# A change to a kernel

A Trainium2 kernel in raw Bass. Each change is traced through the code before it is run; then its result is given, and at the end why.

## The inputs

From the reference program:

~~~python
kernel_name = 'mk_lm_tower_d1_tok_ids256_r4_f9e41c'
~~~

The reference program's inputs, by name, type and shape:

~~~text
x: int32 [16, 128]
fside_BS_continuous_positions: float32 [16, 128]
L0_tok_emb: float32 [64, 64]
L0_tok_locality_shapes: float32 [64, 4]
L0_tok_w1: float32 [128, 64, 7]
L0_tok_b1: float32 [128]
L0_tok_w2: float32 [64, 128, 5]
L0_tok_b2: float32 [64]
L0_tok_w3: float32 [1, 64, 3]
L0_tok_b3: float32 [1]
L0_tok_multiscale_widths: float32 [4]
L0_tok_scale_weights: float32 [4]
L0_attn_log_lambda_real: float32 [64]
L0_attn_lambda_imag: float32 [64]
L0_attn_log_dt: float32 [64]
L0_attn_B: float32 [64, 64]
L0_attn_C_real: float32 [64, 64]
L0_attn_C_imag: float32 [64, 64]
L0_ffn_W1: float32 [64, 256]
L0_ffn_b1: float32 [256]
L0_ffn_Wg: float32 [256, 8]
L0_ffn_bg: float32 [8]
L0_ffn_Wd: float32 [8, 256, 64]
L0_ffn_bd: float32 [8, 64]
~~~

## The kernel

This version passes the check below. Parts that the changes do not touch are left out, as marked.

~~~python
from contextlib import ExitStack
import concourse.bass as bass
import numpy as np
from concourse import mybir
ALU = mybir.AluOpType
ACT = mybir.ActivationFunctionType
F32 = mybir.dt.float32
BF16 = mybir.dt.bfloat16
F32R = mybir.dt.float32r
I32 = mybir.dt.int32
P = 128
NB = 16
G = 4
GB = NB // G
T = GB * P
D = 64
V = 64
NL = 4
NS = 4
C1 = 128
K1, K2, K3 = 7, 5, 3
HID = 256
KH = HID // P
NE = 8
PADX = P + 6
PADH = P + 4
TURN = 2.0 ** 26
TURN_MASK = 0x3FFFFFC
PI_BELOW = 3.1415925
EPS = 1e-5
ROUND = 1.5 * 2.0 ** 23
def columns(*parts):
    at, out = 0, {}
    for name, width in parts:
        out[name] = slice(at, at + width)
        at += width
    return out, at
SMALL, NSMALL = columns(
# ... lines 39 to 41 left out
STATE, NSTATE = columns(("B", 2 * P), ("C_re", D), ("C_im", D), ("W1", HID), ("Wg", KH * NE))
def repeat(ap, axis, n):
    ap = ap.unsqueeze(axis)
    shape = list(ap.shape)
    shape[axis] = n
    return ap.broadcast_to(shape)
def tower(nc, x, positions, small, w1, w2, state, wd, bd, out):
    ctx = ExitStack()
    with ctx:
        def sb(name, shape, dt=F32):
            return ctx.enter_context(nc.sbuf_tensor(name, shape, dt))
        def sem(name):
            return ctx.enter_context(nc.semaphore(name))
        pair = [ctx.enter_context(nc.psum_tensor(f"pair{i}", [P, 2, T], F32)) for i in range(2)]
        bank = [pair[i // 2][:, i % 2, :] for i in range(4)]
        bank += [ctx.enter_context(nc.psum_tensor(f"bank{i}", [P, T], F32))[:, :] for i in range(4, 6)]
        state_bank, layer_bank = bank[4], bank[5]
        hid_pair = ctx.enter_context(nc.psum_tensor("hid_pair", [P, 2, T], F32))
# ... lines 60 to 62 left out
        sm = sb("sm", [P, NSMALL])
# ... lines 64 to 70 left out
        def col(name):
            return sm[:, SMALL[name]]
        identity = sm[:, SMALL["shift"].start + 1:SMALL["shift"].start + 1 + P]
        def shift(k):
            return sm[:, SMALL["shift"].start + k:SMALL["shift"].start + k + P]
# ... lines 76 to 100 left out
        picked = sb("picked", [P, G, GB, D])
        wave = sb("wave", [P, G, NS * T])
        angle = sb("angle", [P, G, NS * T], I32)
        bell = sb("bell", [P, G, NS * T])
        bdr = [bell[0:96, G - 1, k * NE * D:(k + 1) * NE * D] for k in (1, 2)]
        basis = sb("basis", [P, G, T])
        neg_pi = sb("neg_pi", [P, 1])
# ... lines 108 to 121 left out
        W = GB * D
        def spent_rows(k):
            return spent[:, :, k * W:(k + 1) * W].rearrange("p g (b d) -> p g b d", b=GB)
        normed = [spent_rows(0), spent_rows(1)]
        xT, x2T = (spent[:, :, k * W:(k + 1) * W].rearrange("p g (b t) -> p g b t", b=2) for k in (2, 3))
        scaled, result = spent_rows(4), spent_rows(5)
        H = bell[:, :, 0:KH * T].rearrange("p g (k t) -> p g k t", k=KH)
        neg_C_im = sb("neg_C_im", [P, D])
        spar = sb("spar", [P, 32])
        powers = sb("powers", [P, 2, P + 1])
        ptmp = sb("ptmp", [P, 4, P])
        drive_tab = sb("drive_tab", [P, P])
        turn_tab = sb("turn_tab", [P, 2, P])
        decay = sb("decay", [P, GB, P])
        logits = sb("logits", [P, G, GB, NE])
        top = sb("top", [P, G, GB])
        below = sb("below", [P, G, GB, NE])
        chosen = sb("chosen", [P, G, GB, NE], I32)
        expl = sb("expl", [P, G, GB, NE])
        denom = sb("denom", [P, G, GB])
        prob = sb("prob", [P, G, GB])
        with ExitStack() as early:
            def early_sb(name, shape, dt=F32):
                return early.enter_context(nc.sbuf_tensor(name, shape, dt))
            onehot = early_sb("onehot", [P, NB, PADX], F32R)
            onehot_b = early_sb("onehot_b", [V, NB, P], BF16)
            w1p = [early_sb(f"w1p{i}", [P, 4, C1], F32R) for i in range(2)]
            h1 = early_sb("h1", [P, NB, PADH])
            h2 = early_sb("h2", [P, G // 2, GB, P])
        wd_high, wd_low = (sb(f"wd_{n}", [P, KH, NE * D], F32R) for n in ("high", "low"))
        H_high, H_low = (sb(f"H_{n}", [P, 2, KH, T], F32R) for n in ("high", "low"))
        ld = {n: sem(f"ld_{n}") for n in ("x", "pos", "small", "w1", "w2", "state", "wd", "bd")}
        stored = sem("stored")
        dve_chain, pool_chain = sem("dve_chain"), sem("pool_chain")
        s_pad = sem("s_pad")
        s_cst = sem("s_cst")
        s_emb_split = sem("s_emb_split")
        s_onehot = sem("s_onehot")
        s_w1_part = sem("s_w1_part")
        s_bd_part, s_bd_left = sem("s_bd_part"), sem("s_bd_left")
        s_dist, s_picked0 = sem("s_dist"), sem("s_picked0")
        s_copied = [sem("s_copied0"), sem("s_copied1")]
        s_bd_split = sem("s_bd_split")
        s_shapes_mm, s_shapes, s_emb_mm = sem("s_shapes_mm"), sem("s_shapes"), sem("s_emb_mm")
        s_conv1, s_h1 = sem("s_conv1"), sem("s_h1")
        s_conv2, s_h2 = sem("s_conv2"), sem("s_h2")
        s_taps_mm, s_taps = sem("s_taps_mm"), sem("s_taps")
        s_ctx_mm, s_ctx = sem("s_ctx_mm"), sem("s_ctx")
        s_amp_exp, s_negb3 = sem("s_amp_exp"), sem("s_negb3")
        s_gain, s_amps = sem("s_gain"), sem("s_amps")
        s_phase, s_ampden = sem("s_phase"), sem("s_ampden")
        s_z, s_z_pool, s_angle = sem("s_z"), sem("s_z_pool"), sem("s_angle")
        s_square, s_square_pool, s_bell, s_cos = sem("s_square"), sem("s_square_pool"), sem("s_bell"), sem("s_cos")
        s_prod, s_basis, s_basis_pool = sem("s_prod"), sem("s_basis"), sem("s_basis_pool")
        s_sexp, s_spar_neg = sem("s_sexp"), sem("s_spar_neg")
        s_neg_C = sem("s_neg_C")
        s_tables = sem("s_tables")
        s_field, s_ha = sem("s_field"), sem("s_ha")
        s_mv = [sem("s_mv0"), sem("s_mv1")]
        s_rstd = [sem("s_rstd0"), sem("s_rstd1")]
        s_normed = [sem("s_normed0"), sem("s_normed1")]
        s_turn = [sem("s_turn0"), sem("s_turn1")]
        s_xT = [sem("s_xT0"), sem("s_xT1")]
        s_v, s_drive = sem("s_v"), sem("s_drive")
        s_turned = sem("s_turned")
        s_y, s_hb = sem("s_y"), sem("s_hb")
        s_wd_split, s_H_split = sem("s_wd_split"), sem("s_H_split")
        s_hid, s_H = sem("s_hid"), sem("s_H")
        s_logit, s_lread, s_below = sem("s_logit"), sem("s_lread"), sem("s_below")
        s_expl, s_prob = sem("s_expl"), sem("s_prob")
        s_exp_mm = [sem("s_exp_mm0"), sem("s_exp_mm1")]
        s_last_mm, s_last_copied = sem("s_last_mm"), sem("s_last_copied")
        s_result, s_last = sem("s_result"), sem("s_last")
        scale_pairs = [slice(k * T, (k + 2) * T) for k in range(0, NS, 2)]
        def widths_away(engine, g):
            return engine.tensor_tensor(
                wave[:, g, :].rearrange("p (s t) -> p s t", s=NS),
                repeat(dist[:, g * GB:(g + 1) * GB, :].rearrange("p b t -> p (b t)"), 1, NS),
                repeat(inv_width[:, g, :, :].rearrange("p s b -> p (s b)"), 2, P), ALU.mult)
        def z_is_there(engine, g):
            if g < G - 1:
                engine.wait_ge(s_z, g + 1)
            else:
                engine.wait_ge(s_z_pool, 1)
        block = ctx.enter_context(nc.Block())
        @block.sync
        def _(sp):
            sp.dma_start(sm[:, :], small).then_inc(ld["small"], 16)
            for half in range(2):
                rows = slice(half * V, half * V + V)
                sp.dma_start(bytes_pad[rows, :, 3 - half:3 - half + P], repeat(x, 0, V)).then_inc(ld["x"], 16)
            sp.dma_start(posb[:, :, :], repeat(positions, 0, P)).then_inc(ld["pos"], 16)
            sp.dma_start(w2_sb[:, :, :], w2).then_inc(ld["w2"], 16)
            sp.dma_start(st_sb[:, :], state).then_inc(ld["state"], 16)
            sp.dma_start(wd_sb[:, :, :], wd).then_inc(ld["wd"], 16)
            for g in range(G):
                if g < G - 1:
                    sp.wait_ge(s_result, g + 1)
                else:
                    sp.wait_ge(s_last, GB)
                sp.dma_start(out[g * GB:(g + 1) * GB].rearrange("b p d -> p b d"),
                             result[:, g]).then_inc(stored, 16)
            sp.wait_ge(stored, 16 * G)
        @block.gpsimd
        def _(pool):
            count = [0]
            def link(ins):
                count[0] += 1
                ins.then_inc(pool_chain, 1)
                pool.wait_ge(pool_chain, count[0])
            for half in range(2):
                rows = slice(half * V, half * V + V)
                for cols in (slice(0, 3 - half), slice(3 - half + P, PADX)):
                    pool.memset(bytes_pad[rows, :, cols], -1).then_inc(s_pad, 1)
                    pool.wait_ge(s_pad, 1 + 2 * half + (cols.start > 0))
            pool.memset(neg_pi[:, :], -PI_BELOW)
            pool.memset(h1[:, :, 0:2], 0.0)
            pool.memset(h1[:, :, 2 + P:], 0.0)
            pool.memset(ones[:, :], 1.0).then_inc(s_cst, 1)
            pool.memset(picked[:, :, :, :], 0.0).then_inc(s_picked0, 1)
            link(pool.memset(decay[:, :, :], 1.0))
            pool.memset(decay[:, :, 0:1], 0.0)
            link(pool.memset(minus_half[:, :], -0.5))
            slot = iter(range(32))
            def new():
                k = next(slot)
                return spar[:, k:k + 1]
            lam, dt = new(), new()
            pool.wait_ge(s_sexp, 2)
            dtc, hr, hi = new(), new(), new()
            link(pool.tensor_scalar(dtc, dt, 0.005, 0.1, ALU.max, ALU.min))
            link(pool.tensor_tensor(hr, dtc, lam, ALU.mult))
            link(pool.tensor_scalar(hr, hr, -0.5, None, ALU.mult))
            link(pool.tensor_tensor(hi, dtc, col("im"), ALU.mult))
            link(pool.tensor_scalar(hi, hi, 0.5, None, ALU.mult))
            low, high, hi2, d2, n2, inv = new(), new(), new(), new(), new(), new()
            link(pool.tensor_scalar(low, hr, -1.0, 1.0, ALU.mult, ALU.add))
            link(pool.tensor_scalar(high, hr, 1.0, None, ALU.add))
            link(pool.tensor_tensor(hi2, hi, hi, ALU.mult))
            link(pool.tensor_tensor(d2, low, low, ALU.mult))
# ... lines 262 to 267 left out
            link(pool.tensor_tensor(rho2, n2, inv, ALU.mult))
            link(pool.tensor_scalar(zero, rho2, 1e-30, None, ALU.is_lt))
            link(pool.tensor_scalar(rho, rho2, 1e-30, None, ALU.max))
            link(pool.tensor_tensor(irho, rho, minus_half[:, 0:1], ALU.pow))
            link(pool.tensor_tensor(rho, rho2, irho, ALU.mult))
# ... lines 273 to 285 left out
            while m < P:
# ... lines 287 to 293 left out
                m *= 2
            pool.wait_ge(s_dist, 1)
            widths_away(pool, G - 1).then_inc(s_z_pool, 1)
            pool.wait_ge(s_z, 3)
# ... lines 298 to 306 left out
            link(pool.tensor_tensor(t0, b_re, col("half1"), ALU.mult))
            link(pool.tensor_tensor(mix_s, mix_s, t0, ALU.subtract))
            cos_t, sin_t = powers[:, 0, 0:P], powers[:, 1, 0:P]
            link(pool.tensor_scalar(ptmp[:, 0, :], cos_t, mix_c, None, ALU.mult))
            link(pool.tensor_scalar(ptmp[:, 1, :], sin_t, mix_s, None, ALU.mult))
            link(pool.tensor_tensor(drive_tab[:, :], ptmp[:, 0, :], ptmp[:, 1, :], ALU.add))
            def last_tables():
                link(pool.tensor_scalar(ptmp[:, 0, :], cos_t, col("half0"), None, ALU.mult))
                link(pool.tensor_scalar(ptmp[:, 1, :], sin_t, col("half1"), None, ALU.mult))
                link(pool.tensor_tensor(turn_tab[:, 0, :], ptmp[:, 0, :], ptmp[:, 1, :], ALU.subtract))
                link(pool.tensor_scalar(ptmp[:, 2, :], sin_t, col("half0"), None, ALU.mult))
                link(pool.tensor_scalar(ptmp[:, 3, :], cos_t, col("half1"), None, ALU.mult))
                link(pool.tensor_tensor(turn_tab[:, 1, :], ptmp[:, 2, :], ptmp[:, 3, :], ALU.add))
                pool.tensor_scalar(decay[:, :, :], decay[:, :, :], rho, None, ALU.mult).then_inc(s_tables, 1)
            def sum_scales(g):
                pool.wait_ge(s_prod, NS * (g + 1))
                w = bell[:, g, :].rearrange("p (s t) -> p s t", s=NS)
                link(pool.tensor_tensor(w[:, 0:2, :], w[:, 0:2, :], w[:, 2:4, :], ALU.add))
                pool.tensor_tensor(basis[:, g, :], w[:, 0, :], w[:, 1, :], ALU.add).then_inc(s_basis_pool, 1)
            def inv_std(n, g):
                pool.wait_ge(s_mv[n], g + 1)
                link(pool.tensor_scalar(var_eps[:, n, g, :], mean_var[:, n, g, :, 1], EPS, None, ALU.add))
                pool.tensor_scalar(negated[:, n, g, :], mean_var[:, n, g, :, 0], -1.0, None, ALU.mult)
                link(pool.tensor_tensor(rstd[:, n, g, :], var_eps[:, n, g, :], minus_half[:, 0:GB], ALU.pow))
                pool.tensor_tensor(offset[:, n, g, :], negated[:, n, g, :], rstd[:, n, g, :],
                                   ALU.mult).then_inc(s_rstd[n], 1)
            def finish(g):
                if g == 0:
                    pool.wait_ge(s_prob, 1)
                for h in range(2):
                    pool.wait_ge(s_copied[h], NE * (g + 1))
                link(pool.tensor_tensor(
                    scaled[:, g].rearrange("p (b h) d -> p b h d", h=2),
                    picked[:, g].rearrange("p (b h) d -> p b h d", h=2),
                    repeat(prob[:, g].rearrange("p (h b) -> p b h", h=2), 3, D), ALU.mult))
                pool.tensor_tensor(result[:, g], scaled[:, g], h_b[:, g], ALU.add).then_inc(s_result, 1)
            last_tables()
            inv_std(0, 0)
            inv_std(0, 1)
            sum_scales(2)
            inv_std(1, 0)
            sum_scales(3)
            inv_std(0, 2)
# ... lines 350 to 356 left out
        def _(act):
# ... lines 358 to 363 left out
            act.wait_ge(ld["bd"], 16)
            act.copy(bdh[0][:], bd_sb[:]).then_inc(s_bd_part, 1)
            act.wait_ge(s_bd_left, 1)
            act.copy(bdh[1][:], bdr[0]).then_inc(s_bd_part, 1)
            act.wait_ge(s_shapes_mm, 1)
            act.copy(shapes[:, :, :].rearrange("p b c -> p (b c)"), bank[4][:, 0:NB * NL]).then_inc(s_shapes, 1)
            act.wait_ge(s_shapes, 1)
            act.activation(amp_exp[:, :], shapes[:, :, 2], ACT.Exp, scale=-1.0).then_inc(s_amp_exp, 1)
            act.wait_ge(ld["state"], 16)
            act.activation(neg_C_im[:, :], st_sb[:, STATE["C_im"]], ACT.Copy, scale=-1.0).then_inc(s_neg_C, 1)
            act.wait_ge(s_bd_left, 2)
            act.copy(bdh[2][:], bdr[1]).then_inc(s_bd_part, 1)
            def conv1_out(g):
                act.wait_ge(s_conv1, g + 1)
                act.activation(h1[:, g * GB:(g + 1) * GB, 2:2 + P],
                               bank[g].rearrange("p (b s) -> p b s", b=GB), ACT.Gelu,
                               bias=col("b1")).then_inc(s_h1, 1)
            def square(g):
                z_is_there(act, g)
                act.activation(bell[:, g, :], wave[:, g, :], ACT.Square).then_inc(s_square, 1)
            def load_gelu():
                act.activation(unused[:, :], neg_pi[:, :], ACT.Gelu)
            def square_is_there(g):
                if g == 2:
                    act.wait_ge(s_square_pool, 1)
                else:
                    act.wait_ge(s_square, min(g + 1, G - 1))
            def gaussian(g):
                square_is_there(g)
                act.activation(bell[:, g, :], bell[:, g, :], ACT.Exp, scale=-0.5).then_inc(s_bell, 1)
            def cosine(g):
                act.wait_ge(s_angle, g + 1)
                square_is_there(g)
                for part in scale_pairs:
                    act.activation(wave[:, g, part], angle[:, g, part], ACT.Sin, bias=neg_pi[:, 0:1],
                                   scale=2.0 * PI_BELOW / TURN).then_inc(s_cos, 1)
# ... lines 400 to 406 left out
            for q in range(G // 2):
                act.wait_ge(s_conv2, q + 1)
                act.activation(h2[:, q, :, :].rearrange("p b s -> p (b s)"), bank[2 * q], ACT.Gelu,
                               bias=col("b2")).then_inc(s_h2, 1)
            gaussian(0)
            act.wait_ge(s_taps_mm, 1)
            act.copy(taps[:, :, :].rearrange("p b k -> p (b k)"), bank[1][:, 0:NB * K3]).then_inc(s_taps, 1)
            gaussian(1)
            act.wait_ge(s_ctx_mm, 1)
            act.wait_ge(s_negb3, 1)
            act.activation(ctx_exp[:, :], bank[3][:, 0:NB], ACT.Exp, bias=neg_b3[:, 0:1],
                           scale=-1.0).then_inc(s_ctx, 1)
            cosine(0)
            cosine(1)
            def field_out(g):
                act.wait_ge(s_field, g + 1)
                act.copy(h_a[:, g, :, :].rearrange("p b d -> p (b d)"), bank[g][:, 0:GB * D]).then_inc(s_ha, 1)
            def transposed_out(n, g):
                act.wait_ge(s_turn[n], g + 1)
                act.copy((xT, x2T)[n][:, g].rearrange("p b t -> p (b t)"), turn_bank[n]).then_inc(s_xT[n], 1)
            def normalise(n, g):
                act.wait_ge(s_rstd[n], g + 1)
                for b in range(GB):
                    ins = act.activation(normed[n][:, g, b, :], (h_a, h_b)[n][:, g, b, :], ACT.Identity,
                                         scale=rstd[:, n, g, b:b + 1], bias=offset[:, n, g, b:b + 1])
                ins.then_inc(s_normed[n], 1)
            def hidden(g):
                act.wait_ge(s_hid, g + 1)
                for k in range(KH):
                    act.activation(H[:, g, k, :].rearrange("p (h t) -> p h t", h=2),
                                   hid_pair[:, :, k * 2 * P:(k + 1) * 2 * P], ACT.Gelu,
                                   bias=sm[:, SMALL["ffn_b1"].start + k:SMALL["ffn_b1"].start + k + 1]).then_inc(s_H, 1)
            gaussian(2)
            square(3)
            gaussian(3)
            field_out(0)
            cosine(2)
            normalise(0, 0)
            field_out(1)
            transposed_out(0, 0)
            cosine(3)
            load_gelu()
            normalise(0, 1)
            transposed_out(0, 1)
            normalise(1, 0)
# ... lines 452 to 456 left out
            normalise(1, 1)
            transposed_out(1, 1)
            field_out(3)
            hidden(1)
            normalise(0, 3)
            normalise(1, 2)
            transposed_out(0, 3)
            transposed_out(1, 2)
            hidden(2)
            normalise(1, 3)
            transposed_out(1, 3)
            hidden(3)
            act.wait_ge(s_below, G)
            act.activation(expl[:, :, :, :], below[:, :, :, :], ACT.Exp).then_inc(s_expl, 1)
        @block.vector
        def _(dve):
            count = [0]
            def link(ins):
                count[0] += 1
                ins.then_inc(dve_chain, 1)
                dve.wait_ge(dve_chain, count[0])
            dve.wait_ge(ld["small"], 16)
            table = sm[0:V, SMALL["emb"]]
            link(dve.tensor_copy(embp[0][:], table))
            link(dve.tensor_tensor(embr[0][:], table, embp[0][:], ALU.subtract))
            link(dve.tensor_copy(embp[1][:], embr[0][:]))
            link(dve.tensor_tensor(embr[1][:], embr[0][:], embp[1][:], ALU.subtract))
            dve.tensor_copy(embp[2][:], embr[1][:]).then_inc(s_emb_split, 1)
            link(dve.tensor_tensor(scale_w[:, :], col("weights"), col("weights"), ALU.mult))
            dve.wait_ge(ld["w1"], 16)
            dve.tensor_copy(w1p[0][:], w1_sb[:]).then_inc(s_w1_part, 1)
            dve.wait_ge(s_w1_part, 1)
            dve.tensor_tensor(w1p[1][:], w1_sb[:], w1p[0][:].bitcast(F32), ALU.subtract).then_inc(s_w1_part, 1)
            dve.wait_ge(s_pad, 4)
            dve.wait_ge(ld["x"], 32)
            dve.tensor_scalar(onehot_b[:, :, :], bytes_pad[0:V, :, 3:3 + P], sm[0:V, SMALL["value"]], None,
                              ALU.is_equal).then_inc(s_onehot, 1)
            dve.tensor_scalar(onehot[:, :, :], bytes_pad[:, :, :], col("value"), None,
                              ALU.is_equal).then_inc(s_onehot, 1)
            for k in range(2):
                dve.wait_ge(s_bd_part, k + 1)
                dve.tensor_tensor(bdr[k], bd_sb[:] if k == 0 else bdr[0], bdh[k][:], ALU.subtract).then_inc(s_bd_left, 1)
            dve.wait_ge(s_shapes, 1)
            lp = [shapes[:, :, k] for k in range(NL)]
# ... lines 501 to 512 left out
            dve.tensor_scalar(phase[:, :, :, :],
                              repeat(phase_tmp[:, 2, :].rearrange("p (g b) -> p g b", g=G), 2, NS),
                              0.75, TURN, ALU.add, ALU.mult).then_inc(s_phase, 1)
            dve.wait_ge(ld["pos"], 16)
            dve.tensor_tensor(dist[:, :, :], posb[:, :, :], repeat(center[:, :], 2, P),
                              ALU.subtract).then_inc(s_dist, 1)
            dve.wait_ge(s_dist, 1)
            def z(g):
                widths_away(dve, g).then_inc(s_z, 1)
            def turns(g):
                z_is_there(dve, g)
                link(dve.scalar_tensor_tensor(
                    out=angle[:, g, :].rearrange("p (s t) -> p s t", t=P),
                    in0=wave[:, g, :].rearrange("p (s t) -> p s t", t=P), scalar=TURN,
                    in1=repeat(phase[:, g, :, :].rearrange("p s b -> p (s b)"), 2, P),
                    op0=ALU.mult, op1=ALU.add))
                dve.tensor_scalar(angle[:, g, :], angle[:, g, :], TURN_MASK, None,
                                  ALU.bitwise_and).then_inc(s_angle, 1)
            def biases():
                dve.wait_ge(s_bd_part, 3)
                for k in range(3):
                    ins = dve.tensor_copy(bdp[32 * k:32 * k + 32, :], bdh[k][32 * k:32 * k + 32, :])
                ins.then_inc(s_bd_split, 1)
            def split_weights():
                dve.wait_ge(ld["wd"], 16)
                link(dve.tensor_copy(wd_high[:, :, :], wd_sb[:, :, :]))
                dve.tensor_tensor(wd_low[:, :, :], wd_sb[:, :, :], wd_high[:, :, :].bitcast(F32), ALU.subtract).then_inc(s_wd_split, 1)
            def split_hidden(g):
                if g > 1:
                    for h in range(2):
                        dve.wait_ge(s_exp_mm[h], g - 1)
                for k in range(KH):
                    dve.wait_ge(s_H, KH * g + k + 1)
                    link(dve.tensor_copy(H_high[:, g % 2, k, :], H[:, g, k, :]))
                    dve.tensor_tensor(H_low[:, g % 2, k, :], H[:, g, k, :], H_high[:, g % 2, k, :].bitcast(F32),
                                      ALU.subtract).then_inc(s_H_split, 1)
            def gates():
                dve.wait_ge(s_ctx, 1)
                dve.wait_ge(s_ampden, 1)
                for q in range(2):
                    cols = slice(8 * q, 8 * q + 8)
                    ins = dve.scalar_tensor_tensor(
                        out=amp_tmp[:, 1, cols].rearrange("p (r b) -> p r b", r=2),
                        in0=ctx_exp[:, cols].rearrange("p (b r) -> p r b", r=2), scalar=1.0,
                        in1=amp_tmp[:, 0, cols].rearrange("p (r b) -> p r b", r=2), op0=ALU.add, op1=ALU.mult)
                link(ins)
                dve.reciprocal(gain[:, :], amp_tmp[:, 1, :]).then_inc(s_gain, 1)
                dve.wait_ge(s_gain, 1)
                for q in range(2):
                    b = slice(8 * q, 8 * q + 8)
                    dve.wait_ge(s_emb_mm, q + 1)
                    dve.tensor_tensor(amps[:, b, :], bank[4 + q].rearrange("p (b d) -> p b d", d=D),
                                      repeat(gain[:, b], 2, D), ALU.mult).then_inc(s_amps, 1)
            def product(g):
                for s in range(NS):
                    if s % 2 == 0:
                        dve.wait_ge(s_cos, 2 * g + s // 2 + 1)
                    part = slice(s * T, (s + 1) * T)
                    dve.scalar_tensor_tensor(out=bell[:, g, part], in0=bell[:, g, part],
                                             scalar=scale_w[:, s:s + 1], in1=wave[:, g, part],
                                             op0=ALU.mult, op1=ALU.mult).then_inc(s_prod, 1)
            def sum_scales(g):
                dve.wait_ge(s_prod, NS * (g + 1))
                w = bell[:, g, :].rearrange("p (s t) -> p s t", s=NS)
                link(dve.tensor_tensor(w[:, 0:2, :], w[:, 0:2, :], w[:, 2:4, :], ALU.add))
                dve.tensor_tensor(basis[:, g, :], w[:, 0, :], w[:, 1, :], ALU.add).then_inc(s_basis, 1)
            def moments(n, g):
                if n == 0:
                    dve.wait_ge(s_ha, g + 1)
                for b in range(GB):
                    ins = dve.bn_stats(stats[:, n, g, b, :], (h_a, h_b)[n][:, g, b, :])
                link(ins)
                for b in range(GB):
                    ins = dve.bn_aggr(mean_var[:, n, g, b, :], stats[:, n, g, b, :])
                ins.then_inc(s_mv[n], 1)
            def recurrence(g):
# ... lines 589 to 591 left out
                dve.tensor_tensor(drive[:, g, :].rearrange("p (b t) -> p b t", b=GB),
                                  state_bank.rearrange("p (b t) -> p b t", b=GB),
                                  repeat(drive_tab[:, :], 1, GB), ALU.mult).then_inc(s_drive, 1)
                dve.wait_ge(s_drive, g + 1)
                link(dve.tensor_tensor_scan(modes[:, g, :], decay[:, :, :].rearrange("p b t -> p (b t)"),
                                            drive[:, g, :], 0.0, ALU.mult, ALU.add))
                for r in range(2):
                    ins = dve.tensor_tensor(turned[:, g, r, :].rearrange("p (b t) -> p b t", b=GB),
                                            modes[:, g, :].rearrange("p (b t) -> p b t", b=GB),
                                            repeat(turn_tab[:, r, :], 1, GB), ALU.mult)
                ins.then_inc(s_turned, 1)
            def residual(g):
                dve.wait_ge(s_y, g + 1)
                dve.wait_ge(s_ha, g + 1)
                dve.tensor_tensor(h_b[:, g, :, :].rearrange("p b d -> p (b d)"),
                                  h_a[:, g, :, :].rearrange("p b d -> p (b d)"),
                                  layer_bank[:, 0:GB * D], ALU.add).then_inc(s_hb, 1)
                dve.wait_ge(s_hb, g + 1)
                moments(1, g)
            def route(g):
                dve.wait_ge(s_logit, g + 1)
                dve.tensor_tensor(logits[:, g, :, :], logit_bank[:, 0:GB * NE].rearrange("p (b e) -> p b e", b=GB),
                                  repeat(col("bg"), 1, GB), ALU.add).then_inc(s_lread, 1)
                dve.wait_ge(s_lread, g + 1)
                link(dve.tensor_reduce(top[:, g, :], logits[:, g, :, :], mybir.AxisListType.X, ALU.max))
                dve.tensor_tensor(below[:, g, :, :], logits[:, g, :, :],
                                  repeat(top[:, g, :], 2, NE), ALU.subtract).then_inc(s_below, 1)
                dve.wait_ge(s_below, g + 1)
                link(dve.tensor_scalar(chosen[:, g, :, :], below[:, g, :, :], 0.0, None, ALU.is_ge))
            def pick(g, h):
                if g == 0:
                    dve.wait_ge(s_picked0, 1)
                dve.wait_ge(s_exp_mm[h], g + 1)
                for e in reversed(range(NE)):
                    if e < NE - 1:
                        dve.wait_ge(s_copied[h], NE * g + NE - 1 - e)
                    dve.copy_predicated(
                        picked[:, g, :, :].rearrange("p (b h) d -> p h b d", h=2)[:, h],
                        repeat(chosen[:, g, 2 * h:2 * h + 2, e], 2, D),
                        pair[h][:, :, e * D:(e + 1) * D]).then_inc(s_copied[h], 1)
            def pick_last(jj):
                dve.wait_ge(s_last_mm, jj + 1)
                for e in reversed(range(NE)):
                    if e < NE - 1:
                        dve.wait_ge(s_last_copied, NE * jj + NE - 1 - e)
                    dve.copy_predicated(
                        picked[:, G - 1, 2 * jj + 1, :], repeat(chosen[:, G - 1, 2 + jj, e:e + 1], 2, D)[:, 0],
                        pair[1][:, jj, e * D:(e + 1) * D]).then_inc(s_last_copied, 1)
            def probability():
                dve.wait_ge(s_expl, 1)
                link(dve.tensor_reduce(denom[:, :, :].rearrange("p g b -> p (g b)"),
                                       expl[:, :, :, :].rearrange("p g b e -> p (g b) e"),
                                       mybir.AxisListType.X, ALU.add))
                dve.reciprocal(prob[:, :, :], denom[:, :, :]).then_inc(s_prob, 1)
            def finish_last(b):
                dve.scalar_tensor_tensor(
                    out=result[:, G - 1, b, :], in0=picked[:, G - 1, b, :],
                    scalar=prob[:, G - 1, 2 * (b % 2) + b // 2:2 * (b % 2) + b // 2 + 1],
                    in1=h_b[:, G - 1, b, :], op0=ALU.mult, op1=ALU.add).then_inc(s_last, 1)
            z(0)
            dve.wait_ge(s_phase, 1)
            turns(0)
            z(1)
            turns(1)
            z(2)
            turns(2)
            dve.wait_ge(s_amp_exp, 1)
            dve.tensor_scalar(amp_tmp[:, 0, :], amp_exp[:, :], 1.0, None, ALU.add).then_inc(s_ampden, 1)
            biases()
            turns(3)
# ... lines 662 to 680 left out
            residual(2)
            pick(0, 0)
            split_hidden(1)
            route(1)
            recurrence(3)
            pick(0, 1)
            residual(3)
            pick(1, 0)
            split_hidden(2)
            route(2)
            pick(1, 1)
            pick(2, 0)
            split_hidden(3)
            pick(2, 1)
            route(3)
            pick(3, 0)
            probability()
            dve.wait_ge(s_prob, 1)
            dve.wait_ge(s_copied[0], NE * G)
            finish_last(0)
            finish_last(2)
            for jj in range(2):
                pick_last(jj)
                dve.wait_ge(s_last_copied, NE * (jj + 1))
                finish_last(2 * jj + 1)
        @block.tensor
        def _(pe):
            def keep_warm(n, free):
                for _ in range(n):
                    pe.matmul(bank[free], w1p[0][:, 0, :], w1p[0][:].rearrange("p j c -> p (j c)"),
                              start=True, stop=True)
            pe.wait_ge(s_w1_part, 1)
            keep_warm(9, 7)
            pe.wait_ge(s_emb_split, 1)
            pe.wait_ge(s_onehot, 1)
            def look_up(where, b, cols):
                for part in range(3):
                    mm = pe.matmul(where, onehot_b[:, b, :], embp[part][:, cols],
                                   start=(part == 0), stop=(part == 2))
                return mm
            for b in range(NB):
                mm = look_up(bank[4][:, b * NL:(b + 1) * NL], b, slice(D, D + NL))
            mm.then_inc(s_shapes_mm, 1)
            pe.wait_ge(s_w1_part, 2)
# ... lines 725 to 751 left out
            for q in range(2):
                for b in range(8):
                    mm = look_up(bank[4 + q][:, b * D:(b + 1) * D], 8 * q + b, slice(0, D))
                mm.then_inc(s_emb_mm, 1)
            pe.wait_ge(s_taps, 1)
# ... lines 757 to 760 left out
            def field(g):
                pe.wait_ge(s_amps, g // 2 + 1)
                if g < 2:
                    pe.wait_ge(s_basis, g + 1)
                else:
                    pe.wait_ge(s_basis_pool, g - 1)
                for b in range(GB):
                    mm = pe.matmul(bank[g][:, b * D:(b + 1) * D], basis[:, g, b * P:(b + 1) * P],
                                   amps[:, g * GB + b, :], start=True, stop=True)
                mm.then_inc(s_field, 1)
            def turn(n, g):
                pe.wait_ge(s_normed[n], g + 1)
                if n == 0 and g:
                    pe.wait_ge(s_drive, g)
                if n == 1 and g:
                    pe.wait_ge(s_H, KH * g)
                for c in range(2):
                    mm = pe.transpose(turn_bank[n][:, c * P:(c + 1) * P],
                                      normed[n][:, g, 2 * c:2 * c + 2, :].rearrange("p b d -> p (b d)"), identity)
                mm.then_inc(s_turn[n], 1)
            def inputs_in(g):
                if g == 0:
                    pe.wait_ge(ld["state"], 16)
                pe.wait_ge(s_xT[0], g + 1)
                for h in range(2):
                    mm = pe.matmul(state_bank[:, h * 2 * P:(h + 1) * 2 * P], B_rows[h],
                                   xT[:, g].rearrange("p b t -> p (b t)"), start=True, stop=True)
                mm.then_inc(s_v, 1)
            def outputs(g):
                if g == 0:
                    pe.wait_ge(s_neg_C, 1)
                pe.wait_ge(s_turned, g + 1)
                if g:
                    pe.wait_ge(s_hb, g)
                for j in range(GB):
                    b = 2 * (j % 2) + j // 2
                    for r, c in ((0, C_re), (1, neg_C_im[:, :])):
                        mm = pe.matmul(layer_bank[:, b * D:(b + 1) * D], turned[:, g, r, j * P:(j + 1) * P], c,
                                       start=(r == 0), stop=(r == 1))
                mm.then_inc(s_y, 1)
            def hidden(g):
                pe.wait_ge(s_xT[1], g + 1)
                if g:
                    pe.wait_ge(s_lread, g)
                for k in range(KH):
                    for h in range(2):
                        rows = slice(h * D, (h + 1) * D)
                        mm = pe.matmul(hid_pair[:, h, k * 2 * P:(k + 1) * 2 * P], W1[rows, k * P:(k + 1) * P],
                                       x2T[rows, g].rearrange("p b t -> p (b t)"), start=True, stop=True)
                mm.then_inc(s_hid, 1)
            def gate(g):
                pe.wait_ge(s_H, KH * (g + 1))
                for j in range(GB):
                    for k in range(KH):
                        mm = pe.matmul(logit_bank[:, j * NE:(j + 1) * NE], H[:, g, k, j * P:(j + 1) * P], Wg[:, k, :],
                                       start=(k == 0), stop=(k == KH - 1))
                mm.then_inc(s_logit, 1)
            def experts(g, h):
                pe.wait_ge(s_H_split, KH * (g + 1))
                if g == 0:
                    pe.wait_ge(s_wd_split, 1)
                    pe.wait_ge(s_bd_split, 1)
                if g == 0:
                    pe.wait_ge(s_ha, 2 * h + 2)
                if g:
                    pe.wait_ge(s_copied[h], NE * g)
                for jj in range(2):
                    j = 2 * h + jj
                    for k in range(KH):
                        cols = slice(j * P, (j + 1) * P)
                        for n, (hidden_part, weights) in enumerate((
                                (H_high, wd_high), (H_high, wd_low), (H_low, wd_high))):
                            pe.matmul(pair[h][:, jj, :], hidden_part[:, g % 2, k, cols], weights[:, k, :],
                                      start=(k == 0 and n == 0), stop=False)
                    mm = pe.matmul(pair[h][:, jj, :], ones[:, :], bdp[:, :], start=False, stop=True)
                    if (g, h) == (G - 1, 1):
                        mm.then_inc(s_last_mm, 1)
                if (g, h) != (G - 1, 1):
                    mm.then_inc(s_exp_mm[h], 1)
            keep_warm(30, 7)
            field(0)
# ... lines 842 to 883 left out
def _pack(table, width, **parts):
    out = np.zeros((P, width), np.float32)
    for name, a in parts.items():
        out[0:a.shape[0], table[name]] = a.reshape(a.shape[0], -1)
    return out
def _rows(a):
    return np.broadcast_to(a.reshape(1, -1), (P, a.size))
def kernel(x, fside_BS_continuous_positions, L0_tok_emb, L0_tok_locality_shapes, L0_tok_w1, L0_tok_b1,
# ... lines 892 to 905 left out
        SMALL, NSMALL, shift=shift,
# ... lines 907 to 914 left out
        ffn_b1=a["L0_ffn_b1"].reshape(KH, P).T, bg=_rows(a["L0_ffn_bg"]))
# ... lines 916 to 922 left out
    state = _pack(
        STATE, NSTATE, B=B_rows.reshape(P, 2 * P), C_re=twice(a["L0_attn_C_real"].T),
# ... lines 925 to 933 left out
    ins = [nc.dram_tensor(n, v.shape, mybir.dt.from_np(v.dtype), kind="ExternalInput").ap()
           for n, v in arrays.items()]
    out = nc.dram_tensor("out", (NB, P, D), F32, kind="ExternalOutput").ap()
# ... lines 937 to 940 left out
~~~

## The check

Each version is built for the chip and then run in the instruction-level simulator with its race detector on. The run must end, and the outputs must be finite and agree with the reference within bounds. A version can fail by a data race, a semaphore race, a deadlock, NaN or inf, wrong values, a read of memory that it has not written, or a refusal by the build. The simulator fills memory that was never written with NaN and refuses most reads of bytes that still belong to an earlier tile. The race detector takes semaphore waits and drains, with what follows from them, as order. Queue order serves between TensorE's matmuls and transposes, except in the row-tile case below; on another engine it does not order a compute instruction's write after an earlier compute instruction's read, whatever the distance. It also counts as data races, when nothing orders them, two engines on one PSUM bank and 32-partition quadrant, reads included; two matmuls from different row tiles of one tiling mode into one bank and quadrant; and two Pool instructions in which different Q7 cores both read or both write the same 16 partitions, the cores being counted from each operand's start partition. A wait on an engine's compute instruction covers its earlier compute instructions. Most reads of SBUF or PSUM bytes last written under another tensor's name are refused, padding included.

## Change 1, to the kernel above

~~~diff
--- before.py
+++ after.py
@@ -133,10 +133,11 @@
         drive_tab = sb("drive_tab", [P, P])
         turn_tab = sb("turn_tab", [P, 2, P])
         decay = sb("decay", [P, GB, P])
-        logits = sb("logits", [P, G, GB, NE])
+        ladder = sb("ladder", [P, G, GB, 2 * NE - 2])
+        logits = ladder[:, :, :, 0:NE]
         top = sb("top", [P, G, GB])
         below = sb("below", [P, G, GB, NE])
-        chosen = sb("chosen", [P, G, GB, NE], I32)
+        later = sb("later", [P, G, GB, NE - 1], I32)
         expl = sb("expl", [P, G, GB, NE])
         denom = sb("denom", [P, G, GB])
         prob = sb("prob", [P, G, GB])
@@ -159,7 +160,7 @@
         s_onehot = sem("s_onehot")
         s_w1_part = sem("s_w1_part")
         s_bd_part, s_bd_left = sem("s_bd_part"), sem("s_bd_left")
-        s_dist, s_picked0 = sem("s_dist"), sem("s_picked0")
+        s_dist = sem("s_dist")
         s_copied = [sem("s_copied0"), sem("s_copied1")]
         s_bd_split = sem("s_bd_split")
         s_shapes_mm, s_shapes, s_emb_mm = sem("s_shapes_mm"), sem("s_shapes"), sem("s_emb_mm")
@@ -186,11 +187,11 @@
         s_turned = sem("s_turned")
         s_y, s_hb = sem("s_y"), sem("s_hb")
         s_wd_split, s_H_split = sem("s_wd_split"), sem("s_H_split")
-        s_hid, s_H = sem("s_hid"), sem("s_H")
+        s_hid, s_H, s_H_high = sem("s_hid"), sem("s_H"), sem("s_H_high")
         s_logit, s_lread, s_below = sem("s_logit"), sem("s_lread"), sem("s_below")
         s_expl, s_prob = sem("s_expl"), sem("s_prob")
         s_exp_mm = [sem("s_exp_mm0"), sem("s_exp_mm1")]
-        s_last_mm, s_last_copied = sem("s_last_mm"), sem("s_last_copied")
+        s_last_mm = sem("s_last_mm")
         s_result, s_last = sem("s_result"), sem("s_last")
         scale_pairs = [slice(k * T, (k + 2) * T) for k in range(0, NS, 2)]
         def widths_away(engine, g):
@@ -238,7 +239,6 @@
             pool.memset(h1[:, :, 0:2], 0.0)
             pool.memset(h1[:, :, 2 + P:], 0.0)
             pool.memset(ones[:, :], 1.0).then_inc(s_cst, 1)
-            pool.memset(picked[:, :, :, :], 0.0).then_inc(s_picked0, 1)
             link(pool.memset(decay[:, :, :], 1.0))
             pool.memset(decay[:, :, 0:1], 0.0)
             link(pool.memset(minus_half[:, :], -0.5))
@@ -334,7 +334,7 @@
                 if g == 0:
                     pool.wait_ge(s_prob, 1)
                 for h in range(2):
-                    pool.wait_ge(s_copied[h], NE * (g + 1))
+                    pool.wait_ge(s_copied[h], g + 1)
                 link(pool.tensor_tensor(
                     scaled[:, g].rearrange("p (b h) d -> p b h d", h=2),
                     picked[:, g].rearrange("p (b h) d -> p b h d", h=2),
@@ -436,6 +436,12 @@
                     act.activation(H[:, g, k, :].rearrange("p (h t) -> p h t", h=2),
                                    hid_pair[:, :, k * 2 * P:(k + 1) * 2 * P], ACT.Gelu,
                                    bias=sm[:, SMALL["ffn_b1"].start + k:SMALL["ffn_b1"].start + k + 1]).then_inc(s_H, 1)
+                if g > 1:
+                    for h in range(2):
+                        act.wait_ge(s_exp_mm[h], g - 1)
+                for k in range(KH):
+                    act.wait_ge(s_H, KH * g + k + 1)
+                    act.copy(H_high[:, g % 2, k, :], H[:, g, k, :]).then_inc(s_H_high, 1)
             gaussian(2)
             square(3)
             gaussian(3)
@@ -466,7 +472,7 @@
             normalise(1, 3)
             transposed_out(1, 3)
             hidden(3)
-            act.wait_ge(s_below, G)
+            act.wait_ge(s_below, 1)
             act.activation(expl[:, :, :, :], below[:, :, :, :], ACT.Exp).then_inc(s_expl, 1)
         @block.vector
         def _(dve):
@@ -542,8 +548,7 @@
                     for h in range(2):
                         dve.wait_ge(s_exp_mm[h], g - 1)
                 for k in range(KH):
-                    dve.wait_ge(s_H, KH * g + k + 1)
-                    link(dve.tensor_copy(H_high[:, g % 2, k, :], H[:, g, k, :]))
+                    dve.wait_ge(s_H_high, KH * g + k + 1)
                     dve.tensor_tensor(H_low[:, g % 2, k, :], H[:, g, k, :], H_high[:, g % 2, k, :].bitcast(F32),
                                       ALU.subtract).then_inc(s_H_split, 1)
             def gates():
@@ -613,40 +618,42 @@
                 dve.tensor_tensor(logits[:, g, :, :], logit_bank[:, 0:GB * NE].rearrange("p (b e) -> p b e", b=GB),
                                   repeat(col("bg"), 1, GB), ALU.add).then_inc(s_lread, 1)
                 dve.wait_ge(s_lread, g + 1)
-                link(dve.tensor_reduce(top[:, g, :], logits[:, g, :, :], mybir.AxisListType.X, ALU.max))
-                dve.tensor_tensor(below[:, g, :, :], logits[:, g, :, :],
-                                  repeat(top[:, g, :], 2, NE), ALU.subtract).then_inc(s_below, 1)
-                dve.wait_ge(s_below, g + 1)
-                link(dve.tensor_scalar(chosen[:, g, :, :], below[:, g, :, :], 0.0, None, ALU.is_ge))
+                link(dve.tensor_tensor(ladder[:, g, :, 8:12], ladder[:, g, :, 0:8:2], ladder[:, g, :, 1:8:2], ALU.max))
+                link(dve.tensor_tensor(ladder[:, g, :, 12:14], ladder[:, g, :, 8:12:2], ladder[:, g, :, 9:12:2],
+                                       ALU.max))
+                link(dve.tensor_tensor(later[:, g, :, :], ladder[:, g, :, 0:14:2], ladder[:, g, :, 1:14:2], ALU.is_lt))
+            def softmax_in():
+                link(dve.tensor_tensor(top[:, :, :], ladder[:, :, :, 12], ladder[:, :, :, 13], ALU.max))
+                dve.tensor_tensor(below[:, :, :, :], logits, repeat(top[:, :, :], 3, NE),
+                                  ALU.subtract).then_inc(s_below, 1)
+            def knock_out(g, h, rows, level):
+                n, first = NE >> (level + 1), (0, 4, 6)[level]
+                held = pair[h][:, rows, :].rearrange("p j (e two d) -> p j e two d", two=2, d=D << level)
+                return dve.copy_predicated(
+                    held[:, :, 0:n, 0, 0:D],
+                    repeat(later[:, g, 2 * h + rows.start:2 * h + rows.stop, first:first + n], 3, D),
+                    held[:, :, 0:n, 1, 0:D])
             def pick(g, h):
-                if g == 0:
-                    dve.wait_ge(s_picked0, 1)
                 dve.wait_ge(s_exp_mm[h], g + 1)
-                for e in reversed(range(NE)):
-                    if e < NE - 1:
-                        dve.wait_ge(s_copied[h], NE * g + NE - 1 - e)
-                    dve.copy_predicated(
-                        picked[:, g, :, :].rearrange("p (b h) d -> p h b d", h=2)[:, h],
-                        repeat(chosen[:, g, 2 * h:2 * h + 2, e], 2, D),
-                        pair[h][:, :, e * D:(e + 1) * D]).then_inc(s_copied[h], 1)
-            def pick_last(jj):
-                dve.wait_ge(s_last_mm, jj + 1)
-                for e in reversed(range(NE)):
-                    if e < NE - 1:
-                        dve.wait_ge(s_last_copied, NE * jj + NE - 1 - e)
-                    dve.copy_predicated(
-                        picked[:, G - 1, 2 * jj + 1, :], repeat(chosen[:, G - 1, 2 + jj, e:e + 1], 2, D)[:, 0],
-                        pair[1][:, jj, e * D:(e + 1) * D]).then_inc(s_last_copied, 1)
+                for level in range(3):
+                    link(knock_out(g, h, slice(0, 2), level))
+                dve.tensor_copy(picked[:, g, :, :].rearrange("p (b h) d -> p h b d", h=2)[:, h],
+                                pair[h][:, :, 0:D]).then_inc(s_copied[h], 1)
+            def pick_last(h, jj):
+                if h == 1:
+                    dve.wait_ge(s_last_mm, jj + 1)
+                for level in range(3):
+                    link(knock_out(G - 1, h, slice(jj, jj + 1), level))
             def probability():
                 dve.wait_ge(s_expl, 1)
                 link(dve.tensor_reduce(denom[:, :, :].rearrange("p g b -> p (g b)"),
                                        expl[:, :, :, :].rearrange("p g b e -> p (g b) e"),
                                        mybir.AxisListType.X, ALU.add))
                 dve.reciprocal(prob[:, :, :], denom[:, :, :]).then_inc(s_prob, 1)
-            def finish_last(b):
+            def finish_last(h, jj):
+                b, j = 2 * jj + h, 2 * h + jj
                 dve.scalar_tensor_tensor(
-                    out=result[:, G - 1, b, :], in0=picked[:, G - 1, b, :],
-                    scalar=prob[:, G - 1, 2 * (b % 2) + b // 2:2 * (b % 2) + b // 2 + 1],
+                    out=result[:, G - 1, b, :], in0=pair[h][:, jj, 0:D], scalar=prob[:, G - 1, j:j + 1],
                     in1=h_b[:, G - 1, b, :], op0=ALU.mult, op1=ALU.add).then_inc(s_last, 1)
             z(0)
             dve.wait_ge(s_phase, 1)
@@ -693,16 +700,17 @@
             split_hidden(3)
             pick(2, 1)
             route(3)
-            pick(3, 0)
+            softmax_in()
+            dve.wait_ge(s_exp_mm[0], G)
+            for jj in range(2):
+                pick_last(0, jj)
             probability()
             dve.wait_ge(s_prob, 1)
-            dve.wait_ge(s_copied[0], NE * G)
-            finish_last(0)
-            finish_last(2)
             for jj in range(2):
-                pick_last(jj)
-                dve.wait_ge(s_last_copied, NE * (jj + 1))
-                finish_last(2 * jj + 1)
+                finish_last(0, jj)
+            for jj in range(2):
+                pick_last(1, jj)
+                finish_last(1, jj)
         @block.tensor
         def _(pe):
             def keep_warm(n, free):
@@ -823,7 +831,7 @@
                 if g == 0:
                     pe.wait_ge(s_ha, 2 * h + 2)
                 if g:
-                    pe.wait_ge(s_copied[h], NE * g)
+                    pe.wait_ge(s_copied[h], g)
                 for jj in range(2):
                     j = 2 * h + jj
                     for k in range(KH):
~~~

### Trace

1. Hunks in order.
- `logits` becomes a view of `ladder` [P,4,4,14]. `chosen` becomes `later` [P,4,4,7] I32.
- `s_picked0` and `s_last_copied` go. `s_H_high` is new.
- The Pool memset of `picked` goes. `finish` waits for `s_copied[h]` at g+1.
- ACT `hidden` gains two waits and two copies into `H_high`. The final ACT wait becomes `s_below` ≥ 1.
- DVE `split_hidden` loses its copy. `route` builds pair maxima and flags. `softmax_in` and `knock_out` are new. `pick`, `pick_last`, `finish_last` and the DVE tail are rewritten.
- PE `experts` waits for `s_copied[h]` at g.

2. Ladder indices. Logits sit at 0..7. `8:12` takes max(0,1), (2,3), (4,5), (6,7). `12:14` takes max(8,9), (10,11). `0:14:2` and `1:14:2` both have 7 elements, ending at 12 and 13. Width 2*8-2 = 14 holds them. Each step reads the previous one's output, and each is wrapped in `link`. The first follows `wait_ge(s_lread, g + 1)`. The same-engine read-after-write hazard of the Trainium skill's VectorE page is met by waits.

3. Does the knockout select the right expert? Level 0: n=4, first=0, d=64, so 512/(2·64)=4 pairs; columns 0,128,256,384 take from 64,192,320,448. Level 1: n=2, first=4, d=128; columns 0,256 take from 128,384. Level 2: n=1, first=6, d=256; column 0 takes from 256. Flags 4,5 compare pair maxima and flag 6 compares half maxima, so column block 0 ends as the argmax. On a tie `is_lt` is 0 and the lower index stays; formerly `reversed(range(NE))` left the lowest index last, the same result. Values agree.

4. Legality of `copy_predicated`. Output and data are fp32 in PSUM, the mask int32 in SBUF. The VectorE limit in the Trainium skill's PSUM page is one tensor input from PSUM; the data is the only one, and the output is a 4-byte dtype. Shapes are [P,2,n,64] for all three: three free dims. The mask slice `2*h+rows.start:2*h+rows.stop` is 0:2 or 2:4, or one row in the tail. Source and destination columns are disjoint within an instruction. Levels are linked.

5. Does anything read unwritten `picked` without the memset? `pick(g,h)` copies `pair[h][:, :, 0:D]` into blocks b=2jj+h, and h=0,1 fill all four for g=0..2. `finish` reads those after `s_copied[h]` ≥ g+1. Group 3 no longer uses `picked`: `finish_last` reads `pair[h][:, jj, 0:D]`. The other Pool memsets retain `s_cst` and links behind them. Closed.

6. `s_copied[h]` counts: pick(0,h), (1,h), (2,h) give 1, 2, 3. `experts(1)` waits 1, `experts(3)` waits 3. The counted copy follows linked knockouts, so PE's overwrite of pair[h] follows every DVE access. No wait needs 4: `sp.wait_ge(s_last, GB)` guards the last store, and four `finish_last` calls give 4.

7. Tail banks. `s_exp_mm[0]` ≥ 4 is reached by experts(3,0), so pair[0] is quiet. For h=1, jj=0 the DVE touches only `pair[1][:, 0:1]` after `s_last_mm` ≥ 1, while PE may write `pair[1][:, 1]`, the other 2 KiB bank. jj=1 waits for 2. `finish_last` has one PSUM input, `h_b` and `prob` in SBUF; index j=2h+jj equals the old 2*(b%2)+b//2. The links order knockouts ahead, `wait_ge(s_prob, 1)` orders prob, and residual(3) waited on `s_hb`.

8. `softmax_in`: all four ladders are linked before it. `top` is linked before `below`. `below` is one instruction over [P,4,4,8] and increments `s_below` to 1, so ACT's wait for 1 covers all groups. `top` and logits are no longer rewritten afterwards.

9. ACT copies into `H_high`. Read-after-write: `act.wait_ge(s_H, KH*g+k+1)` with values 1,2 at g=0; 5,6 at g=2; 7,8 at g=3. DVE waits on the same number of `s_H_high`, which also implies H is written. Does ACT overwrite slot g%2 too early? At g=2 it waits for both `s_exp_mm` ≥ 1. Those experts waited for `s_H_split` ≥ 2, so both PE's reads and DVE's subtract of group 0 are finished. At g=3 the same holds with 2 and 4. `H_low` retains its own DVE waits.

10. Do the new ACT waits close a cycle? At hidden(2) ACT needs experts(0,0) and (0,1). They need splits of group 0 and `s_ha` ≥ 4; field_out(3) precedes hidden(1) on ACT. PE's order is left out, so suppose PE must first do something fed by ACT after hidden(2): that is normalise(1,3), transposed_out(1,3) or hidden(3). These need residual(3) on DVE, which stands after pick(0,1), hence after experts(0,1). The unchanged order therefore cannot place them before it. gate(2) and turn(1,3) need only `s_H` ≥ 6, raised before the new waits. recurrence(3), which precedes pick(0,1), needs transposed_out(0,3), issued before hidden(2).

11. At hidden(3) ACT needs experts(1,0) and (1,1), which need split 1 and pick(0,h). split_hidden(1) needs `s_H_high` ≥ 4, raised by hidden(1) without a reuse wait. gate(3) needs gelus issued before the waits. ACT's remaining work is exp, needed only by `probability`, after every split. DVE reaches `softmax_in` with split_hidden(3) fed by hidden(3). No cycle in sight.

12. `H_high` reuses bytes of the early tensors. Offsets in the overlay: wd parts 0..8192, `H_high` 8192..16384, over `onehot`, `onehot_b` and `w1p`. Could ACT write there before they are spent? It follows `s_hid` ≥ 1, a PE increment that covers PE's earlier lookups and convolutions; PE waited for the DVE that wrote those tensors. `keep_warm` reads `w1p[0]` (12672..14720, slot 1, written from hidden(1) on). Printed calls come before field(0); any others are left out (part of kernel), and its printed target, bank 7, leaves no sign of a later one. Closed for the printed lines.

13. ACT writing F32R: the copy converts on output, and `H_low` subtracts whatever `H_high` holds, so the two still sum to H. Gate logits use full H, so routing is unaffected. SBUF growth is 896+448-1024 = 320 bytes per partition.

14. No fault was found. The riskiest new access is ACT's overwrite of the `H_high` slot, closed by `act.wait_ge(s_exp_mm[h], g - 1)`; next is the in-place PSUM knockout, closed by `link(knock_out(...))`. The forecast is a pass, with remaining doubt on the omitted PE order and the builder's operand checks.

Verdict before the run: it passes the check (chance of passing: 86 in 100).

### Result

The version passed the check. It also gave the right result on a Trainium2 chip.

## Why change 1 passed

A near version failed with a data race:

~~~text
PsumBankConflict: PSUM bank conflict (core 0): PE WRITE(hid_pair) and the earlier Activation READ(hid_pair) both use PSUM bank 6, partitions 0-31, and nothing orders them: the earlier instruction is Activation instruction #57 and engine PE is only synchronized with Activation instructions through #56.
Prior Instruction I-425 : ACT Activation out=[dt.float32r@H_high_set+512:[[2048, 128], [1, 512]]] in=[dt.float32@hid_pair_set+256:[[1024, 128], [512, 2], [1, 256]], dt.float32@sm_set+223:[[232, 128], [1, 1]], 1, 0] func=ActivationFunctionType.Gelu  update:S[s_H_high]++1
[cut]
~~~

From that version to this one:

~~~diff
--- before.py
+++ after.py
@@ -437,10 +437,10 @@
                                    hid_pair[:, :, k * 2 * P:(k + 1) * 2 * P], ACT.Gelu,
                                    bias=sm[:, SMALL["ffn_b1"].start + k:SMALL["ffn_b1"].start + k + 1]).then_inc(s_H, 1)
-                    if k == 0 and g > 1:
-                        for h in range(2):
-                            act.wait_ge(s_exp_mm[h], g - 1)
-                    act.activation(H_high[:, g % 2, k, :].rearrange("p (h t) -> p h t", h=2),
-                                   hid_pair[:, :, k * 2 * P:(k + 1) * 2 * P], ACT.Gelu,
-                                   bias=sm[:, SMALL["ffn_b1"].start + k:SMALL["ffn_b1"].start + k + 1]).then_inc(s_H_high, 1)
+                if g > 1:
+                    for h in range(2):
+                        act.wait_ge(s_exp_mm[h], g - 1)
+                for k in range(KH):
+                    act.wait_ge(s_H, KH * g + k + 1)
+                    act.copy(H_high[:, g % 2, k, :], H[:, g, k, :]).then_inc(s_H_high, 1)
             gaussian(2)
             square(3)
@@ -782,5 +782,5 @@
                     pe.wait_ge(s_drive, g)
                 if n == 1 and g:
-                    pe.wait_ge(s_H_high, KH * g)
+                    pe.wait_ge(s_H, KH * g)
                 for c in range(2):
                     mm = pe.transpose(turn_bank[n][:, c * P:(c + 1) * P],
~~~

The place most easily broken is `hid_pair`, which PE rewrites once ACT has evacuated it. In this version the only printed ACT reads under that name are the two Gelu activations that raise `s_H`. The new copy `act.copy(H_high[:, g % 2, k, :], H[:, g, k, :])` reads SBUF, so `pe.wait_ge(s_H, KH * (g + 1))` in `gate` still covers both of those reads.

The near version took `H_high` from a second Gelu on `hid_pair`, counted by `s_H_high`. The message names that read: `hid_pair` at +256 and `H_high` at +512, so k = 1 in slot 0. It is ACT #57, with PE synchronized only through #56, which fits the `s_H` Gelu just before it.

The PE writer is likely `gate`. It waits on `s_H` alone, and `hidden` waiting for `s_lread` suggests that `logit_bank` lies in `hid_pair`; that definition is left out. The near version did raise the wait in `turn(1, g)` to `s_H_high`, but left `gate` on `s_H`. With the copy, `turn` can wait on `s_H` again.

The deciding rule comes from the message and the Trainium skill's PSUM page: two engines on one bank and quadrant need an order, reads included. The version also gave the right result on the chip; the near version's chip behaviour is not run.

The trace in hindsight. No step's conclusion proved false, but one sentence of step 10 is wrong: `turn(1, 3)` does not need only `s_H` ≥ 6. It also waits for `s_normed[1]` ≥ 4, which `normalise(1, 3)` raises after the new waits in `hidden(2)`. The step's earlier argument about `residual(3)` covers that case, so its conclusion stands. Step 9 comes closest to deciding it: it follows the ACT copies from H into `H_high` and their reuse waits, with the right values (1 for g = 2, 2 for g = 3). No step says that these copies add no ACT read of `hid_pair` after `s_H`, the point on which the near version failed, so the main PSUM risk was never closed.

Steps 10 and 11 rested on the left-out PE order, and step 12 on left-out calls and an assumed overlay of the early tensors. The pass settles, for the simulator, the doubts about deadlock and the builder's operand checks; the chip result was right too.

To carry over. When a change adds an engine's read of a PSUM tensor, or moves where a derived value is read from, list every PE write into those banks, aliases included, and check that the waits PE has passed before it cover the last reader rather than only an earlier one.
